# A change to a kernel

A Trainium2 kernel in raw Bass. Each change is traced through the code before it is run; then its result is given, and at the end why.

## The inputs

The reference program's inputs, by name, type and shape:

~~~text
L0_attn_a_x_in: float32 [8, 512, 128]
L0_attn_a_W_in: float32 [128, 256]
L0_attn_a_W_x: float32 [128, 160]
L0_attn_a_W_dt: float32 [128, 128]
L0_attn_a_b_dt: float32 [128]
L0_attn_a_A_log: float32 [128, 16]
L0_attn_a_D_param: float32 [128]
L0_attn_a_W_out: float32 [128, 128]
L0_attn_a_ln_g: float32 [128]
L0_attn_a_ln_b: float32 [128]
L0_attn_b_Wq: float32 [128, 128]
L0_attn_b_Wk: float32 [128, 128]
L0_attn_b_Wv: float32 [128, 128]
L0_attn_b_Wo: float32 [128, 128]
L0_attn_b_bo: float32 [128]
L0_ffn_w_gate: float32 [352, 128]
L0_ffn_w_up: float32 [352, 128]
L0_ffn_w_down: float32 [128, 352]
L1_attn_a_Wq: float32 [128, 1024]
L1_attn_a_Wk: float32 [128, 1024]
L1_attn_a_Wv: float32 [128, 1024]
L1_attn_a_Wo: float32 [1024, 128]
L1_attn_a_Wf: float32 [128, 16]
L1_attn_a_bf: float32 [16]
L1_attn_a_Wg: float32 [128, 1024]
L1_attn_a_qnw: float32 [1024]
L1_attn_a_knw: float32 [1024]
L1_attn_a_onw: float32 [64]
L1_attn_a_kconv_w: float32 [1024, 4]
L1_attn_a_vconv_w: float32 [1024, 4]
L1_attn_b_qkv_w: float32 [384, 128]
L1_attn_b_qkv_b: float32 [384]
L1_attn_b_out_w: float32 [128, 128]
L1_attn_b_out_b: float32 [128]
L1_ffn_weight: float32 [128, 128]
~~~

## The kernel

This version passes the check below. Parts that the changes do not touch are left out, as marked.

~~~python
from collections import namedtuple
from contextlib import ExitStack
import concourse.bass as bass
from concourse import mybir
F32 = mybir.dt.float32
BF16 = mybir.dt.bfloat16
I32 = mybir.dt.int32
ALU = mybir.AluOpType
ACT = mybir.ActivationFunctionType
AX_X = mybir.AxisListType.X
P = 128
D = 128
B = 8
T = 512
NT = T // P
N_STATE = 16
FF = 352
FQ = 16
FB = FF // FQ
KF = 3
HEADS_A = 16
DH_A = 64
GA = HEADS_A // 2
TAPS = 4
WIN = 2
# ... lines 26 to 28 left out
DH_B = D // HEADS_B
ROPE_ROWS = len(ROPE_ORDER) * DH_B
LATE = 2
# ... lines 32 to 38 stand in the diff
EXP_MASK = 0x7F800000
STEP = 2.0 ** 22
ROUND = 1.5 * STEP
ABOVE = 1.0 + 2.0 ** -21
# ... lines 43 to 60 left out
    def sb(self, name, shape, dt=F32):
        return self.stack.enter_context(self.nc.sbuf_tensor(f"{self.name}_{name}", shape, dt))
    def ps(self, name, shape, dt=F32):
        return self.stack.enter_context(self.nc.psum_tensor(f"{self.name}_ps_{name}", shape, dt))
    def sems(self, names):
        found = {n: self.nc.alloc_semaphore(f"{self.name}_{n}") for n in names.split()}
        self.used += found.values()
        return named(**found)
# ... lines 69 to 79 left out
def pipeline_pairs(engine, step, number=B):
# ... lines 81 to 120 left out
                def widen(k):
                    pe.wait_ge(s.fine, k + 1)
                    pe.wait_ge(s.kept, B)
                    pe.wait_ge(s.sq, B)
                    for j in range(HALF):
                        rows = slice(32 * j, 32 * j + 32)
                        pe.matmul(wide[HALF * k + j][:, :], w.rowsel[rows, :], fine[k][rows, :], start=True, stop=True).then_inc(s.wide, 1)
# ... lines 128 to 183 left out
def prepare_weights(nc, w, X):
    with Stage(nc, "prep") as st:
        nblk = (2 * KF * P + FF) // FQ
        raw = st.sb("raw", [P, nblk, FQ])
        amax = st.sb("amax", [P, nblk])
        scale = st.sb("scale", [P, nblk])
        inv = st.sb("inv", [P, nblk])
        xn = st.sb("xn", [P, nblk, FQ])
        above = st.sb("above", [P, nblk])
        mag = st.sb("mag", [P, nblk, FQ])
        q = st.sb("q", [P, nblk, FQ])
        prod = [st.ps(f"prod{k}", [P, P]) for k in range(2)]
        bias_ps = st.ps("bias", [P, 1])
        tr = [st.ps(f"tr{k}", [P, 512]) for k in range(3)]
        s = st.sems("zero load x step quant prod copied tr trc act")
        with st.block() as block:
# ... lines 200 to 214 left out
            def _(dve):
# ... lines 216 to 220 left out
                    dve.wait_ge(s.step, n)
# ... lines 222 to 228 stand in the diff
                step(dve.tensor_reduce(amax[:, :], raw[:, :, :], AX_X, ALU.max, apply_absolute_value=True))
                step(dve.tensor_scalar(scale[:, :], amax[:, :], 1.0 / 6.0, 1e-12, ALU.mult, ALU.max))
                step(dve.tensor_scalar(above[:, :], amax[:, :], ABOVE / 6.0, ABOVE * 1e-12, ALU.mult, ALU.max))
# ... lines 232 to 279 left out
def ssm_stages(nc, w, X, XN):
    with Stage(nc, "ssm") as outer:
# ... lines 282 to 402 left out
        with Stage(nc, "scan") as st:
            PAIRS = N_STATE // 2
# ... lines 405 to 508 left out
                    def gate(m):
                        pool.wait_ge(s.ysum, m + 1)
                        pool.tensor_tensor(DX[:, m, :], DX[:, m, :], SZ[:, m, :], ALU.mult).then_inc(s.gated, 1)
# ... lines 512 to 535 left out
                    def widen(k):
                        pe.wait_ge(s.fine, k + 1)
                        for j in range(HALF):
                            rows = slice(32 * j, 32 * j + 32)
                            pe.matmul(wide[HALF * k + j][:, :], w.rowgain[rows, :], fine[k][rows, :], start=True, stop=True).then_inc(s.wide, 1)
# ... lines 541 to 573 left out
def ffn0_stages(nc, w, X):
    XB = P // FQ
    PAIRS = B // 2
    def widen(t, n):
        return t.rearrange("p (n o) -> p n o", o=1).broadcast_to([P, t.shape[1], n])
    with Stage(nc, "ffn") as outer:
        XQ = outer.sb("xq", [P, B, T])
        with Stage(nc, "fx") as st:
            TOK = 2 * NT
            NB = TOK * XB
            RING = 3
# ... lines 585 to 588 left out
            amax, normed, above, inv, both = (st.sb(n, [P, PAIRS, NB]) for n in ("amax", "normed", "above", "inv", "both"))
            size, mag, tot, q, xq = ([st.sb(f"{n}{k}", [P, NB, FQ]) for k in range(2)] for n in ("size", "mag", "tot", "q", "xq"))
            s = st.sems("cent sq lnv rough var v1 v2 rstd amax normed above inv both xn size mag tot q xq back out")
            with st.block() as block:
# ... lines 593 to 628 left out
                    def sizes(k):
                        act.wait_ge(s.xn, k + 1)
                        act.wait_ge(s.mag, max(k - 1, 0))
                        act.wait_ge(s.tot, max(k - 1, 0))
                        act.activation(size[k % 2][:, :, :], cps[(PAIRS + k) % RING][:, :, :], ACT.Abs, scale=STEP).then_inc(s.size, 1)
# ... lines 634 to 652 left out
                    def maxima(k):
                        dve.wait_ge(s.sq, TOK * (k + 1))
                        dve.tensor_reduce(amax[:, k, :], cps[k % RING][:, :, :], AX_X, ALU.max, apply_absolute_value=True).then_inc(s.amax, 1)
                    def tokens(t):
                        return t[:, :, :].rearrange("p k (t a) -> p (k t) a", t=TOK)
# ... lines 658 to 678 left out
                    def scaled(k):
                        xn = cps[(PAIRS + k) % RING][:, :, :]
                        dve.wait_ge(s.both, 1)
                        dve.wait_ge(s.cent, PAIRS + k + 1)
                        dve.tensor_tensor(xn, xn, widen(both[:, k, :], FQ), ALU.mult).then_inc(s.xn, 1)
                    def total(k):
                        dve.wait_ge(s.size, k + 1)
                        dve.wait_ge(s.q, max(k - 1, 0))
                        dve.tensor_scalar(mag[k % 2][:, :, :], size[k % 2][:, :, :], ROUND, None, ALU.max).then_inc(s.mag, 1)
                        dve.wait_ge(s.mag, k + 1)
                        dve.tensor_tensor(tot[k % 2][:, :, :], mag[k % 2][:, :, :], cps[(PAIRS + k) % RING][:, :, :], ALU.add).then_inc(s.tot, 1)
# ... lines 690 to 699 left out
                def _(pool):
                    for k in range(PAIRS):
                        pool.wait_ge(s.tot, k + 1)
                        pool.wait_ge(s.xq, max(k - 1, 0))
                        pool.tensor_tensor(q[k % 2][:, :, :], tot[k % 2][:, :, :], mag[k % 2][:, :, :], ALU.subtract).then_inc(s.q, 1)
                        pool.wait_ge(s.q, k + 1)
                        pool.wait_ge(s.back, max(2 * k - 2, 0))
# ... lines 707 to 858 stand in the diff
        uT = st.sb("uT", [P, T])
        V = st.sb("v", [P, NT, P + 1])
        AT = [st.sb(f"at{k}", [P, T - k * P]) for k in range(NT)]
# ... lines 862 to 864 left out
        ups, vps = st.ps("u", [P, T]), st.ps("v", [P, NT, P])
        aps = [st.ps(f"a{k}", [P, T]) for k in range(2)]
        yps = [st.ps(f"y{k}", [P, P + 1]) for k in range(2)]
        tps = st.ps("t", [P, T])
        s = st.sems("ones xc u v uc vc a ac mask y rs ri yt t x")
        with st.block() as block:
            def turn(pe, i, t):
                pe.wait_ge(s.yt, NT * i + t + 1)
                pe.wait_ge(s.x, i)
                pe.transpose(tps[:, t * P:(t + 1) * P], YT[t % 2][:, :], w.ident[:, :]).then_inc(s.t, 1)
# ... lines 875 to 936 left out
def norm_ffn1_stage(nc, w, X, out=None):
    HALF = B // 2
    with Stage(nc, "sf") as st:
# ... lines 940 to 947 left out
        with st.block() as block:
# ... lines 949 to 959 left out
                def widen(k):
                    pe.wait_ge(s.fine, k + 1)
                    pe.wait_ge(s.scaled, HALF * k)
                    for j in range(HALF):
                        rows = slice(32 * j, 32 * j + 32)
                        m = pe.matmul(rps[j][:, :], w.rowsel[rows, :], fine[k][rows, :], start=True, stop=True)
                    m.then_inc(s.wide, 1)
# ... lines 967 to 1037 left out
            if out is not None:
                @block.sync
                def _(sp):
                    for b in range(0, B, 2):
                        sp.wait_ge(s.x, b + 2)
# ... lines 1043 to 1058 stand in the diff
        NC, CR, MHL = held.nc, held.cr, held.mhl
        s = st.sems("ones zero made f ab e ln mn ng cum hi r1 mid r2 lo put")
        with st.block() as block:
            @block.sync
            def _(sp):
                sp.dma_start(held.vec[:, :, :], w.vecg_dram.rearrange("g p c -> p g c")).then_inc(held.loaded, 16)
# ... lines 1065 to 1070 stand in the diff
                sp.dma_start(ncum_rows, NC[:, :, :]).then_inc(held.stored, 16)
# ... lines 1072 to 1087 left out
            def _(dve):
# ... lines 1089 to 1107 left out
                dve.wait_ge(s.hi, 1)
                dve.tensor_tensor(r1[:, :], cum[:, :], NC[:, 0, :], ALU.subtract).then_inc(s.r1, 1)
                dve.wait_ge(s.r1, 1)
                dve.tensor_copy(NC[:, 1, :], r1[:, :]).then_inc(s.mid, 1)
                dve.wait_ge(s.mid, 1)
# ... lines 1113 to 1124 stand in the diff
    CUT = T // FOLD
    ENDING = U // WIN + 2
    rows_dram = nc.dram_tensor("rms_rows", (U // WIN + 4, 96, CUT), F32, kind="Internal").ap()
    roots_dram = rows_dram.rearrange("j (r s) c -> j r (s c)", s=FOLD)
    def real(u):
        return 0 <= u < U
    def seen(u, each=1):
        return each * min(max(u, 0), U)
# ... lines 1133 to 1139 left out
    with Stage(nc, "fu") as st:
        wp, wo, vec = held.wp, held.wo, held.vec
# ... lines 1142 to 1152 left out
        DS = st.sb("ds", [P, 2, T - P])
        RB, RO = st.sb("rb", [P, 2, T]), [st.sb(f"ro{k}", [P, T]) for k in range(2)]
        QN = [st.sb(f"qn{k}", [P, T]) for k in range(3)]
        KN = [st.sb(f"kn{k}", [P, T]) for k in range(3)]
        QM = [st.sb(f"qm{k}", [P, T], BF16) for k in range(2)]
# ... lines 1158 to 1164 stand in the diff
        VAR, ROOT, STEP1, STEP2 = (st.sb(n, [96, CUT]) for n in ("var", "root", "step1", "step2"))
        R = [st.sb(f"r{k}", [96, CUT]) for k in range(2)]
# ... lines 1167 to 1175 stand in the diff
            return 1 if a % 2 == 1 and a < AHEAD - NEAR else 0
# ... lines 1177 to 1205 left out
        with st.block() as block:
            @block.sync
# ... lines 1208 to 1213 stand in the diff
                        n, g = divmod(u, GA)
                        sp.wait_ge(s.sc, seen(u - 2, 3))
# ... lines 1216 to 1221 stand in the diff
                        for j in range(2):
                            for h in range(2):
                                row = ROWS * j + 2 * (u % WIN) + h
                                sp.dma_start(RB[head(h), j, :], roots_dram[u // WIN, row:row + 1, :].broadcast_to([64, T])).then_inc(s.rb, 16)
# ... lines 1226 to 1248 left out
                for k in range(3):
# ... lines 1250 to 1255 stand in the diff
                def scores(b, blocks):
                    k, q, cr = KN[b % 3], QN[b % 3], CR[b % 3]
# ... lines 1258 to 1264 left out
                    for t, at in blocks:
                        for j in range(2):
                            for h in range(2):
# ... lines 1268 to 1280 stand in the diff
                                m = pe.matmul(mps[:, h, at + t * P + 64 * j:at + t * P + 64 * j + 64], w.past2[head(h), j, :], w.eye2[head(h), 0, 0:64], start=False, stop=(j == 1 and t == blocks[-1][0]))
                    m.then_inc(s.mx, 1)
# ... lines 1283 to 1295 left out
                for i in range(-AHEAD, U + OUT + 3):
# ... lines 1297 to 1307 left out
                    if real(a):
                        n, g = divmod(a, GA)
                        pe.wait_ge(s.q2, a)
                        pe.matmul(sps[:, 0, :], wp[:, g, 0, :], XN[:, n, :], start=True, stop=True).then_inc(s.qp, 1)
                    if real(b):
                        pe.wait_ge(s.ml, b + 1)
                        for t in range(NT):
                            k = pe.transpose(mps[:, 1, :].bitcast(BF16)[:, t * P:(t + 1) * P], MHL[:, t, :, :].rearrange("p h c -> p (h c)"), w.identb[:, :])
# ... lines 1316 to 1322 stand in the diff
                    if real(e):
# ... lines 1324 to 1334 left out
                    if real(b):
                        pe.wait_ge(s.qn, b + 1)
                        pe.wait_ge(s.kn, b + 1)
                        pe.wait_ge(crs[b % 3], 32 * (b // 3 + 1))
                        pe.wait_ge(s.q2, seen(a + 1))
                        pe.wait_ge(s.sg, seen(c + 1))
                        scores(b, ((0, 0),))
# ... lines 1342 to 1348 stand in the diff
                    if real(p):
                        pe.wait_ge(s.vc, seen(f + 1))
                        pe.wait_ge(s.ex, 3 * p + 3)
                        pe.wait_ge(s.nc, p)
                        values(p)
                    if real(b):
# ... lines 1355 to 1361 stand in the diff
                        pe.wait_ge(s.q2, d + 1)
# ... lines 1363 to 1374 left out
                    if real(b):
# ... lines 1376 to 1382 stand in the diff
                act.wait_ge(held.loaded, 16 * (GA + 2))
                for i in range(-AHEAD, U + OUT + 1):
# ... lines 1385 to 1393 left out
                    def sums():
# ... lines 1395 to 1462 left out
                    if real(u):
                        act.wait_ge(s.mx, seen(u - 1, 3))
                        act.wait_ge(s.qn, u + 1)
                        act.activation(QM[u % 2][:, :], QN[u % 3][:, :], ACT.Copy).then_inc(s.qm, 1)
                        act.wait_ge(s.kn, u + 1)
# ... lines 1468 to 1473 stand in the diff
                def output(o):
                    dve.wait_ge(s.gated, o + 1)
                    dve.wait_ge(ros[o % 2], 32 * (o // 2 + 1))
                    dve.wait_ge(s.wo, o // 2)
# ... lines 1478 to 1485 left out
                def begin(i):
# ... lines 1487 to 1489 left out
                    dve.tensor_scalar(ROOT[r, :].bitcast(I32), VAR[r, :].bitcast(I32), 1, 0x7fffffff, ALU.logical_shift_right, ALU.bitwise_xor).then_inc(s.bits, 1)
# ... lines 1491 to 1496 stand in the diff
                    def tap(a, j, k, at, before, done):
                        dve.wait_ge(before, a + 1)
                        w = 3 + TAPS * k + TAPS - 1 - j
                        acc = KV[:, at, j:T]
# ... lines 1501 to 1512 stand in the diff
                        tap(a, 2, 0, place(a), s.k1, s.k2)
# ... lines 1514 to 1519 left out
                    if real(e):
                        tap(e, 1, 1, 1, s.tapv, s.v1)
                        tap(e, 2, 1, 1, s.v1, s.v2)
# ... lines 1523 to 1529 stand in the diff
                        means(v)
                    if real(a):
                        dve.wait_ge(s.thk, a + 1)
                        dve.wait_ge(s.kn, seen(a - KR + 1))
# ... lines 1534 to 1536 left out
                    if real(u):
                        dve.wait_ge(s.rb, 64 * (u + 1))
                        dve.wait_ge(s.set, 4)
                        dve.wait_ge(s.sc, seen(u - 2, 3))
                        dve.wait_ge(s.qm, seen(u - 2))
                        dve.wait_ge(s.qc, u + 1)
# ... lines 1543 to 1550 stand in the diff
# ... lines 1551 to 1610 left out
        parts = [outer.sb(n, [P, 2, B, T], BF16) for n in ("hi", "mid", "lo")]
# ... lines 1612 to 1617 left out
        for j, part in ((0, qp), (1, kp)):
# ... lines 1619 to 1627 left out
        comps, sums = st.ps("b", [P, 2, T]), st.ps("s", [P, 2, T])
        rb, rot, d1 = ([st.sb(f"{n}{k}", [P, 2, T]) for k in range(2)] for n in ("rb", "rot", "d1"))
        sq, cl, ln = (st.sb(n, [P, 2, T]) for n in ("sq", "cl", "ln"))
        s = st.sems("main comp v vc ra rb rot sq ss cl ln r un hi d1 mid lo put put0")
        def real(n):
            return 0 <= n < B
# ... lines 1634 to 1732 left out
def rope_attend(nc, w, X, XN, V, parts_dram, stack, first, parts, un):
    ROWS = ROPE_ROWS
    PAIRS = HEADS_B // 2
    GROUPS = HEADS_B // 4
    STEPS = GROUPS * NT
    U = 2 * STEPS
# ... lines 1739 to 1741 left out
    with Stage(nc, "rt") as st:
# ... lines 1743 to 1750 left out
        RING = 3
# ... lines 1752 to 1754 left out
        tps = fps[:, :].rearrange("p (t a b) -> p t a b", t=NT, a=4)
# ... lines 1756 to 1845 left out
                def turn(g):
                    pe.wait_ge(s.osb, g + 1)
                    pe.wait_ge(s.ot, g)
                    if g % GROUPS == 0:
                        pe.wait_ge(s.x, g // GROUPS)
                    for t in range(NT):
                        m = pe.transpose(tps[:, t, :, :].rearrange("p a b -> p (a b)"), osb[g % 2][:, t * P:(t + 1) * P], w.ident[:, :])
                    m.then_inc(s.t, 1)
# ... lines 1854 to 1921 left out
                def turned(n):
                    dve.wait_ge(s.t2, n + 1)
                    dve.wait_ge(s.f, n)
                    dve.tensor_copy(otc[:, :], fps[:, :]).then_inc(s.otc, 1)
                def residual(n):
                    dve.wait_ge(s.f, n + 1)
                    dve.scalar_tensor_tensor(X[:, n, :], fps[:, :], w.bias1[:, 0:1], X[:, n, :], ALU.add, ALU.add).then_inc(s.x, 1)
# ... lines 1929 to 1954 left out
def hybrid_kernel(nc, d, out, stop=99):
    Stage.opened.clear()
    with Stage(nc, "w") as st:
        X = st.sb("X", [P, B, T])
        XN = st.sb("XN", [P, B, T])
        tiles = {}
        loads = []
        def tile(name, dt=F32, dram=None):
            src = d[dram or name]
            t = st.sb(name, list(src.shape), dt)
            idx = tuple(slice(None) for _ in src.shape)
# ... lines 1966 to 1980 stand in the diff
        prepare_weights(nc, w, X)
# ... lines 1982 to 1991 left out
        lo, hi = stop if isinstance(stop, tuple) else (0, stop)
# ... lines 1993 to 1996 left out
def constants():
    import numpy as np
    bf = mybir.dt.np(BF16)
    eye = np.eye(P, dtype=np.float32)
    rows = np.where(np.arange(P) % 32 == 0, 1.0, 0.0)[:, None]
    c = {"ones_mean": np.full((P, P), 1.0 / D, np.float32), "center": (eye - 1.0 / D).astype(np.float32),
         "rowsel": (rows * np.ones((1, P))).astype(np.float32), "ident": eye, "identb": eye.astype(bf), "neg": np.full((P, P), -1.0, np.float32)}
    head, low = np.arange(P) // DH_A, np.arange(P) % DH_A
    sums, outs = np.zeros((P, WIN, 32), np.float32), np.zeros((P, WIN, 32), np.float32)
    c["seld"] = np.zeros((P, 2, WIN, 32), np.float32)
    for u in range(WIN):
        for h in range(2):
            sums[head == h, u, 2 * u + h] = 1.0 / DH_A
# ... lines 2010 to 2018 stand in the diff
    future = np.where(r[None, :] > r[:, None], -1e30, 0.0).astype(np.float32)
    c["mask2"] = np.stack([future[low], future[64 + low]], axis=1).astype(bf)
# ... lines 2021 to 2028 left out
    inv = (np.float32(1.0) / np.float32(1250.0) ** (np.arange(half, dtype=np.float32) / np.float32(half))).astype(np.float32)
# ... lines 2030 to 2043 left out
    wf = np.zeros((D, 2, 32), np.float32)
    for k in range(2):
        wf[:, k, HEADS_A * k:HEADS_A * k + HEADS_A] = i["L1_attn_a_Wf"]
    bf = np.concatenate([i["L1_attn_a_bf"]] * B)
# ... lines 2048 to 2054 left out
    cols = [i["L1_attn_a_qnw"].reshape(GA, P, 1), i["L1_attn_a_knw"].reshape(GA, P, 1), np.broadcast_to(onw[None, :, None], (GA, P, 1)),
            i["L1_attn_a_kconv_w"].reshape(GA, P, TAPS), i["L1_attn_a_vconv_w"].reshape(GA, P, TAPS)]
# ... lines 2057 to 2078 left out
~~~

## The check

Each version is built for the chip and then run in the instruction-level simulator with its race detector on. The run must end, and the outputs must be finite and agree with the reference within bounds. A version can fail by a data race, a semaphore race, a deadlock, NaN or inf, wrong values, a read of memory that it has not written, or a refusal by the build. The simulator fills memory that was never written with NaN and refuses most reads of bytes that still belong to an earlier tile.

## Change 1, to the kernel above

~~~diff
--- before.py
+++ after.py
@@ -32,7 +32,7 @@
 EXP_D, EXP_A, EXP_B, EXP_G, EXP_E, EXP_C = 9.557909280388952, -16.7478739225984, 247.29594496008946, 17499.974169242923, -28150.28595142394, 4.583029329376204e-05
 LOAD_FIRST = 16 * 4 * len(ROPE_ORDER)
 EARLY = ("vecs", "wk0", "wq0", "wv0", "wo0T", "outT", "alog", "ffnT", "ident", "center", "ones_mean", "rowsel")
-LATER = ("rowgain", "win", "wx", "wbc", "wdt", "wout", "neg", "wf", "selq", "selk", "selo", "seld", "pick", "eye2", "mask2", "past2", "identb", "qk1", "v1",
+LATER = ("rowgain", "win", "wx", "wbc", "wdt", "wout", "neg", "wf", "selq", "selk", "selo", "seld", "eye2", "mask2", "past2", "identb", "qk1", "v1",
          "bqk", "cos", "sin", "ones_dh")
 LN_EPS = 1e-5
 RMS_EPS = 1e-6
@@ -222,7 +222,7 @@
                 for k in range(2):
                     pad = (k * KF + 2) * P // FQ
                     dve.memset(raw[FF - 2 * P:P, pad:pad + P // FQ, :], 0.0).then_inc(s.zero, 1)
-                for k, v in enumerate((LN_EPS, RMS_EPS, 1.0, 10.397207708399179, -ROUND, ROUND, ABOVE * 1e-12)):
+                for k, v in enumerate((LN_EPS, RMS_EPS, 1.0, 10.397207708399179)):
                     dve.memset(w.consts[:, k:k + 1], v)
                 dve.wait_ge(s.zero, 2)
                 dve.wait_ge(s.load, 16 * 5)
@@ -707,152 +707,138 @@
                         pool.tensor_tensor(xq[k % 2][:, :, :], q[k % 2][:, :, :], widen(above[:, k, :], FQ), ALU.mult).then_inc(s.xq, 1)
                     pool.wait_ge(s.xq, PAIRS)
         with Stage(nc, "fh") as st:
-            PAIRS, LAG = NT * B // 2, 2
-            gps = st.ps("g", [P, 2, T])
-            ups = st.ps("u", [P, 2, T])
-            tps = [st.ps(f"t{k}", [P, KF, P]) for k in range(2)]
-            yps = [st.ps(f"y{k}", [P, T]) for k in range(2)]
-            gt, size, mag, tot = ([st.sb(f"{n}{k}", [P, 2, FB, FQ]) for k in range(2)] for n in ("gt", "size", "mag", "tot"))
-            h = [st.sb(f"h{k}", [P, 2, FB, FQ]) for k in range(3)]
-            q, hq = ([st.sb(f"{n}{k}", [P, FB, FQ]) for k in range(NT)] for n in ("q", "hq"))
+            G = NT * B
+            LAG = 2
+            gps = [st.ps(f"g{k}", [P, FF]) for k in range(2)]
+            ups = [st.ps(f"u{k}", [P, FB, FQ]) for k in range(4)]
+            tps = st.ps("t", [P, KF, P])
+            yps = st.ps("y", [P, T])
+            gt, q, hq = ([st.sb(f"{n}{k}", [P, FB, FQ]) for k in range(NT)] for n in ("gt", "q", "hq"))
+            size, mag, tot = ([st.sb(f"{n}{k}", [P, 2, FB, FQ]) for k in range(2)] for n in ("size", "mag", "tot"))
             amax, above, inv = ([st.sb(f"{n}{k}", [P, 2, FB]) for k in range(4)] for n in ("amax", "above", "inv"))
             HT = [st.sb(f"ht{k}", [P, KF, T]) for k in range(2)]
-            s = st.sems("g u gt h amax above inv xn size over mag tot q hq t ht y x")
-            LEAST = w.least.rearrange("p (k o) -> p k o", o=1).broadcast_to([P, 2, FB])
+            s = st.sems("g u gt h amax above inv xn size mag tot q hq t ht y x")
             flat = "p a q -> p (a q)"
-            rows = "p e a q -> p e (a q)"
-            blocks = "p e a q -> p (e a) q"
-            def real(k):
-                return 0 <= k < PAIRS
+            def real(j):
+                return 0 <= j < G
             with st.block() as block:
                 @block.tensor
                 def _(pe):
                     def tokens(j):
                         return XQ[:, j // NT, j % NT * P:(j % NT + 1) * P]
-                    def gates(k):
-                        pe.wait_ge(s.gt, k)
-                        for e in range(2):
-                            i = pe.matmul(gps[:, e, 0:FF], tokens(2 * k + e), w.gate[:, :], start=True, stop=True)
-                        i.then_inc(s.g, 1)
-                    def ups_of(k):
-                        pe.wait_ge(s.h, k)
-                        for e in range(2):
-                            i = pe.matmul(ups[:, e, 0:FF], tokens(2 * k + e), w.up[:, :], start=True, stop=True)
-                        i.then_inc(s.u, 1)
+                    def gate(j):
+                        pe.wait_ge(s.gt, max(j - 1, 0))
+                        pe.matmul(gps[j % 2][:, :], tokens(j), w.gate[:, :], start=True, stop=True).then_inc(s.g, 1)
+                    def up(j):
+                        pe.wait_ge(s.tot, max(j - 3, 0))
+                        pe.matmul(ups[j % 4][:, :, :].rearrange(flat), tokens(j), w.up[:, :], start=True, stop=True).then_inc(s.u, 1)
                     def turn(j):
                         pe.wait_ge(s.hq, j + 1)
-                        pe.wait_ge(s.ht, max(2 * j - 2, 0))
+                        pe.wait_ge(s.ht, 2 * j)
                         for c in range(KF):
                             cols = min(P, FF - c * P)
-                            i = pe.transpose(tps[j % 2][0:cols, c, :], hq[j % NT][:, c * P // FQ:(c * P + cols) // FQ, :].rearrange(flat), w.ident[:, :])
+                            i = pe.transpose(tps[0:cols, c, :], hq[j % NT][:, c * P // FQ:(c * P + cols) // FQ, :].rearrange(flat), w.ident[:, :])
                         i.then_inc(s.t, 1)
                     def down(m):
                         pe.wait_ge(s.ht, 2 * NT * (m + 1))
-                        pe.wait_ge(s.x, max(m - 1, 0))
+                        pe.wait_ge(s.x, m)
                         for c in range(KF):
-                            inner = min(P, FF - c * P)
-                            i = pe.matmul(yps[m % 2][:, :], w.down[0:inner, c, :], HT[m % 2][0:inner, c, :], start=(c == 0), stop=(c == KF - 1))
+                            rows = min(P, FF - c * P)
+                            i = pe.matmul(yps[:, :], w.down[0:rows, c, :], HT[m % 2][0:rows, c, :], start=(c == 0), stop=(c == KF - 1))
                         i.then_inc(s.y, 1)
-                    gates(0)
-                    ups_of(0)
-                    gates(1)
-                    for k in range(PAIRS + LAG + 1):
-                        if real(k + 1):
-                            ups_of(k + 1)
-                        if k > LAG and (k - LAG) % 2 == 0:
-                            down((k - LAG) // 2 - 1)
-                        if real(k - LAG):
-                            turn(2 * (k - LAG))
-                        if real(k + 2):
-                            gates(k + 2)
-                        if real(k - LAG):
-                            turn(2 * (k - LAG) + 1)
+                    for j in range(2):
+                        gate(j)
+                        up(j)
+                    for k in range(-1, G // 2 + LAG):
+                        for e in range(2):
+                            if real(2 * (k - LAG) + e):
+                                turn(2 * (k - LAG) + e)
+                            if k >= 0 and real(2 * k + 2 + e):
+                                up(2 * k + 2 + e)
+                        for e in range(2):
+                            if real(2 * k + 4 + e):
+                                gate(2 * k + 4 + e)
+                        if k > LAG and (k - LAG) % 2 == 1:
+                            down((k - LAG) // 2)
                 @block.scalar
                 def _(act):
-                    def gated(k):
-                        act.wait_ge(s.g, k + 1)
-                        act.wait_ge(s.h, max(k - 1, 0))
-                        act.activation(gt[k % 2][:, :, :, :].rearrange(rows), gps[:, :, 0:FF], ACT.Silu).then_inc(s.gt, 1)
+                    def gated(j):
+                        act.wait_ge(s.g, j + 1)
+                        act.wait_ge(s.h, max(j - NT + 1, 0))
+                        act.activation(gt[j % NT][:, :, :].rearrange(flat), gps[j % 2][:, :], ACT.Silu).then_inc(s.gt, 1)
+                    def sized(j):
+                        act.wait_ge(s.xn, j + 1)
+                        act.wait_ge(s.mag, max(j // 2 - 1, 0))
+                        act.activation(size[j // 2 % 2][:, j % 2, :, :], ups[j % 4][:, :, :], ACT.Abs, scale=STEP).then_inc(s.size, 1)
                     def turned(j):
                         m, t = divmod(j, NT)
                         act.wait_ge(s.t, j + 1)
                         act.wait_ge(s.y, max(m - 1, 0))
-                        act.activation(HT[m % 2][:, 0:2, t * P:(t + 1) * P], tps[j % 2][:, 0:2, :], ACT.Copy).then_inc(s.ht, 1)
-                        act.activation(HT[m % 2][0:FF - 2 * P, 2, t * P:(t + 1) * P], tps[j % 2][0:FF - 2 * P, 2, :], ACT.Copy).then_inc(s.ht, 1)
-                    def sized(k):
-                        act.wait_ge(s.xn, k + 1)
-                        act.wait_ge(s.over, max(k - 1, 0))
-                        act.activation(size[k % 2][:, :, :, :], h[k % 3][:, :, :, :], ACT.Abs, scale=STEP).then_inc(s.size, 1)
-                    def over(k):
-                        act.wait_ge(s.size, k + 1)
-                        act.wait_ge(s.q, max(2 * k - 2, 0))
-                        act.activation(mag[k % 2][:, :, :, :], size[k % 2][:, :, :, :], ACT.Relu, bias=w.below_round).then_inc(s.over, 1)
-                    def limited(k):
-                        act.wait_ge(s.over, k + 1)
-                        act.activation(mag[k % 2][:, :, :, :], mag[k % 2][:, :, :, :], ACT.Identity, bias=w.at_round).then_inc(s.mag, 1)
-                    gated(0)
-                    for k in range(PAIRS + LAG):
-                        if real(k + 1):
-                            gated(k + 1)
-                        if real(k - LAG):
-                            turned(2 * (k - LAG))
-                        if real(k):
-                            sized(k)
-                            over(k)
-                        if real(k - LAG):
-                            turned(2 * (k - LAG) + 1)
-                        if real(k):
-                            limited(k)
+                        act.activation(HT[m % 2][:, 0:2, t * P:(t + 1) * P], tps[:, 0:2, :], ACT.Copy).then_inc(s.ht, 1)
+                        act.activation(HT[m % 2][0:FF - 2 * P, 2, t * P:(t + 1) * P], tps[0:FF - 2 * P, 2, :], ACT.Copy).then_inc(s.ht, 1)
+                    for k in range(-1, G // 2 + LAG):
+                        for part, j in ((gated, 2 * k + 2), (turned, 2 * (k - LAG)), (sized, 2 * k)):
+                            for e in range(2):
+                                if real(j + e):
+                                    part(j + e)
                 @block.vector
                 def _(dve):
-                    def product(k):
-                        dve.wait_ge(s.gt, k + 1)
-                        dve.wait_ge(s.u, k + 1)
-                        dve.wait_ge(s.tot, max(k - 2, 0))
-                        dve.tensor_tensor(h[k % 3][:, :, :, :].rearrange(rows), gt[k % 2][:, :, :, :].rearrange(rows), ups[:, :, 0:FF], ALU.mult).then_inc(s.h, 1)
-                    def maxima(k):
-                        dve.wait_ge(s.h, k + 1)
-                        dve.tensor_reduce(amax[k % 4][:, :, :].rearrange("p e a -> p (e a)"), h[k % 3][:, :, :, :].rearrange(blocks), AX_X, ALU.max, apply_absolute_value=True).then_inc(s.amax, 1)
+                    def product(j):
+                        h = ups[j % 4][:, :, :].rearrange(flat)
+                        dve.wait_ge(s.gt, j + 1)
+                        dve.wait_ge(s.u, j + 1)
+                        dve.tensor_tensor(h, gt[j % NT][:, :, :].rearrange(flat), h, ALU.mult).then_inc(s.h, 1)
+                    def maxima(j):
+                        dve.wait_ge(s.h, j + 1)
+                        dve.tensor_reduce(amax[j // 2 % 4][:, j % 2, :], ups[j % 4][:, :, :], AX_X, ALU.max, apply_absolute_value=True).then_inc(s.amax, 1)
                     def scales(k):
                         r = k % 4
-                        dve.wait_ge(s.amax, k + 1)
+                        dve.wait_ge(s.amax, 2 * k + 2)
                         dve.wait_ge(s.hq, max(2 * k - 6, 0))
-                        dve.scalar_tensor_tensor(above[r][:, :, :], amax[r][:, :, :], ABOVE / 6.0, LEAST, ALU.mult, ALU.max).then_inc(s.above, 1)
+                        dve.tensor_scalar(above[r][:, :, :], amax[r][:, :, :], ABOVE / 6.0, ABOVE * 1e-12, ALU.mult, ALU.max).then_inc(s.above, 1)
                         dve.wait_ge(s.above, k + 1)
                         dve.reciprocal(inv[r][:, :, :], above[r][:, :, :]).then_inc(s.inv, 1)
-                    def scaled(k):
-                        hk = h[k % 3][:, :, :, :].rearrange(blocks)
-                        dve.wait_ge(s.inv, k + 1)
-                        dve.tensor_tensor(hk, hk, widen(inv[k % 4][:, :, :].rearrange("p e a -> p (e a)"), FQ), ALU.mult).then_inc(s.xn, 1)
-                    def total(k):
-                        dve.wait_ge(s.mag, k + 1)
+                    def scaled(j):
+                        dve.wait_ge(s.inv, j // 2 + 1)
+                        dve.tensor_tensor(ups[j % 4][:, :, :], ups[j % 4][:, :, :], widen(inv[j // 2 % 4][:, j % 2, :], FQ), ALU.mult).then_inc(s.xn, 1)
+                    def sizes(k):
+                        dve.wait_ge(s.size, 2 * k + 2)
                         dve.wait_ge(s.q, max(2 * k - 2, 0))
-                        dve.tensor_tensor(tot[k % 2][:, :, :, :], mag[k % 2][:, :, :, :], h[k % 3][:, :, :, :], ALU.add).then_inc(s.tot, 1)
-                    def residual(m):
+                        dve.tensor_scalar(mag[k % 2][:, :, :, :], size[k % 2][:, :, :, :], ROUND, None, ALU.max).then_inc(s.mag, 1)
+                    def total(j):
+                        dve.wait_ge(s.mag, j // 2 + 1)
+                        dve.tensor_tensor(tot[j // 2 % 2][:, j % 2, :, :], mag[j // 2 % 2][:, j % 2, :, :], ups[j % 4][:, :, :], ALU.add).then_inc(s.tot, 1)
+                    for k in range(G // 2 + 1):
+                        both = (2 * k, 2 * k + 1) if k < G // 2 else ()
+                        for j in both:
+                            product(j)
+                        if k:
+                            sizes(k - 1)
+                            total(2 * k - 2)
+                            total(2 * k - 1)
+                        for j in both:
+                            maxima(j)
+                        if both:
+                            scales(k)
+                        for j in both:
+                            scaled(j)
+                        m = (k - 4) // 2
+                        if k >= 5 and k % 2 == 1:
+                            dve.wait_ge(s.y, m + 1)
+                            dve.tensor_tensor(X[:, m, :], X[:, m, :], yps[:, :], ALU.add).then_inc(s.x, 1)
+                    for m in range((G // 2 - 5) // 2 + 1, B):
                         dve.wait_ge(s.y, m + 1)
-                        dve.tensor_tensor(X[:, m, :], X[:, m, :], yps[m % 2][:, :], ALU.add).then_inc(s.x, 1)
-                    for k in range(PAIRS):
-                        product(k)
-                        maxima(k)
-                        scales(k)
-                        if k >= 5 and k % 2 == 1:
-                            residual((k - 5) // 2)
-                        scaled(k)
-                        if k:
-                            total(k - 1)
-                    total(PAIRS - 1)
-                    for m in range((PAIRS - 5) // 2 + 1, B):
-                        residual(m)
+                        dve.tensor_tensor(X[:, m, :], X[:, m, :], yps[:, :], ALU.add).then_inc(s.x, 1)
                 @block.gpsimd
                 def _(pool):
-                    for j in range(2 * PAIRS):
-                        pool.wait_ge(s.tot, j // 2 + 1)
+                    for j in range(G):
+                        pool.wait_ge(s.tot, j + 1)
                         pool.wait_ge(s.hq, max(j - NT + 1, 0))
                         pool.tensor_tensor(q[j % NT][:, :, :], tot[j // 2 % 2][:, j % 2, :, :], mag[j // 2 % 2][:, j % 2, :, :], ALU.subtract).then_inc(s.q, 1)
                         pool.wait_ge(s.q, j + 1)
                         pool.wait_ge(s.t, max(j - NT + 1, 0))
                         pool.tensor_tensor(hq[j % NT][:, :, :], q[j % NT][:, :, :], widen(above[j // 2 % 4][:, j % 2, :], FQ), ALU.mult).then_inc(s.hq, 1)
-                    pool.wait_ge(s.hq, 2 * PAIRS)
+                    pool.wait_ge(s.hq, G)
 def linear_attention_stage(nc, w, X, XN):
     with Stage(nc, "la") as st:
         xc = st.sb("xc", [P, T])
@@ -1043,16 +1029,17 @@
                         sp.dma_start(out[:, b:b + 2, :], X[:, b:b + 2, :]).then_inc(s.put, 16)
                     sp.wait_ge(s.put, 16 * B // 2)
 def forgetting_attention_stages(nc, w, X, XN):
+    ncum_dram = nc.dram_tensor("ncum", (P, T), F32, kind="Internal").ap()
     ncum_rows = nc.dram_tensor("ncum_rows", (P, KF, T), BF16, kind="Internal").ap()
     with Stage(nc, "fa") as outer:
-        loaded, stored = outer.sems("loaded stored")
+        loaded, stored, kept = outer.sems("loaded stored kept")
         held = named(
             wp=outer.sb("wp", [P, GA, 4, P]), wo=outer.sb("wo", [P, GA, P]), vec=outer.sb("vec", [P, GA, 3 + 2 * TAPS]), nc=outer.sb("nc", [P, KF, T], BF16), cr=[outer.sb(f"cr{k}", [P, T], BF16) for k in range(3)], mhl=outer.sb("mhl", [P, NT, 2, DH_A], BF16),
-            loaded=loaded, stored=stored,
+            loaded=loaded, stored=stored, kept=kept,
         )
-        forget_gates(nc, w, XN, ncum_rows, held)
-        forget_units(nc, w, X, XN, ncum_rows, held)
-def forget_gates(nc, w, XN, ncum_rows, held):
+        forget_gates(nc, w, XN, ncum_dram, ncum_rows, held)
+        forget_units(nc, w, X, XN, ncum_dram, ncum_rows, held)
+def forget_gates(nc, w, XN, ncum_dram, ncum_rows, held):
     with Stage(nc, "fg") as st:
         fps = st.ps("f", [P, T])
         ab, e, ln, mn, ng, cum, r1, r2, ones = (st.sb(n, [P, T]) for n in ("ab", "e", "ln", "mn", "ng", "cum", "r1", "r2", "ones"))
@@ -1065,6 +1052,8 @@
                 for g in range(GA):
                     sp.dma_start(held.wp[:, g, :, :], w.wp_dram[g]).then_inc(held.loaded, 16)
                 sp.dma_start(held.wo[:, :, :], w.woa_dram.rearrange("g p c -> p g c")).then_inc(held.loaded, 16)
+                sp.wait_ge(s.cum, 1)
+                sp.dma_start(ncum_dram, cum[:, :]).then_inc(held.kept, 16)
                 sp.wait_ge(s.hi, 1)
                 sp.wait_ge(s.mid, 1)
                 sp.wait_ge(s.lo, 1)
@@ -1113,12 +1102,13 @@
                 dve.tensor_tensor(r2[:, :], r1[:, :], NC[:, 1, :], ALU.subtract).then_inc(s.r2, 1)
                 dve.wait_ge(s.r2, 1)
                 dve.tensor_copy(NC[:, 2, :], r2[:, :]).then_inc(s.lo, 1)
-def forget_units(nc, w, X, XN, ncum_rows, held):
+def forget_units(nc, w, X, XN, ncum_dram, ncum_rows, held):
     U = B * GA
     AHEAD = 4 * WIN
     OUT = WIN + 2
     NEAR = 2
     KR, VR, NR = 7, 3, 6
+    LOWEST = -3.0e38
     THIRDS = ((0, slice(0, P)), (1, slice(P, 320)), (3, slice(320, T)))
     ROWS = 2 * WIN
     FOLD = 32 // ROWS
@@ -1158,7 +1148,8 @@
         KM = [st.sb(f"km{k}", [P, T], BF16) for k in range(2)]
         CR, MHL = held.cr, held.mhl
         RR = st.sb("rr", [P, T], BF16)
-        nm = st.sb("nm", [P, NT, 2])
+        top = st.sb("top", [P, NT, 2])
+        NB = [st.sb(f"nb{k}", [P, 2, T]) for k in range(2)]
         SG = st.sb("sg", [P, T])
         OG = [st.sb(f"og{k}", [P, T]) for k in range(2)]
         MS = st.sb("ms", [96, T])
@@ -1167,9 +1158,10 @@
         kvps, sps, mps = (st.ps(n, [P, 2, T]) for n in ("kv", "s", "m"))
         nps, ssps = st.ps("n", [P, T]), st.ps("ss", [P, T])
         s = st.sems("set kp vp tapk tapv k1 k2 k3 v1 v2 v3 thk thv sk sv vt vc qp qc q2 kk sa so dsq msq mso fold bits ya yb yc yd y1 ye yf yg yh yi r rb ro0 ro1 put "
-                    "cr0 cr1 cr2 qn kn qm km mx red hi ml rt rr sc ex pv d1 d2 ds n2 nc gp tg sg gated og wo x")
+                    "cr0 cr1 cr2 nb0 nb1 qn kn qm km mx red hi ml rt rr sc ex pv d1 d2 ds n2 nc gp tg sg gated og wo x")
         crs = (s.cr0, s.cr1, s.cr2)
         ros = (s.ro0, s.ro1)
+        nbs = (s.nb0, s.nb1)
         def head(h):
             return slice(64 * h, 64 * h + 64)
         def place(a):
@@ -1208,6 +1200,7 @@
             def _(sp):
                 sp.wait_ge(held.loaded, 16 * (GA + 2))
                 sp.wait_ge(held.stored, 16)
+                sp.wait_ge(held.kept, 16)
                 for i in range(-AHEAD, U + OUT + 2):
                     u = i + 2
                     if real(u):
@@ -1216,6 +1209,9 @@
                         for h in range(2):
                             row = HEADS_A * n + 2 * g + h
                             sp.dma_start(CR[u % 3][64 * h:64 * h + KF, :], ncum_rows[row, :, :]).then_inc(crs[u % 3], 16)
+                        row = HEADS_A * n + 2 * g
+                        sp.wait_ge(s.red, seen(u - 1, 2 * NT))
+                        sp.dma_start(NB[u % 2][:, :, :], ncum_dram[row:row + 2, :].rearrange("(o h) t -> o h t", o=1).broadcast_to([P, 2, T])).then_inc(nbs[u % 2], 16)
                         sp.wait_ge(s.put, 16 * (u // WIN + 1))
                         sp.wait_ge(s.qn, u)
                         sp.wait_ge(s.kn, u)
@@ -1250,6 +1246,7 @@
                     sp.wait_ge(crs[k], 32 * len(range(k, U, 3)))
                 sp.wait_ge(s.rb, 64 * U)
                 for k in range(2):
+                    sp.wait_ge(nbs[k], 16 * U // 2)
                     sp.wait_ge(ros[k], 32 * len(range(k, U, 2)))
             @block.tensor
             def _(pe):
@@ -1268,13 +1265,9 @@
                                 m = pe.matmul(sps[:, h, at + 64 * j:at + 64 * j + 64], w.mask2[head(h), j, :], w.eye2[head(h), 0, 0:64], start=False, stop=(j == 1 and t == blocks[-1][0]))
                     m.then_inc(s.sc, 1)
                 def maximum(u, blocks):
-                    cr = CR[u % 3]
                     for t, at in blocks:
                         for h in range(2):
                             pe.matmul(mps[:, h, at:at + (t + 1) * P], QM[u % 2][head(h), t * P:(t + 1) * P], KM[u % 2][head(h), 0:(t + 1) * P], start=(at == 0), stop=False)
-                    for t, at in blocks:
-                        for h in range(2):
-                            pe.matmul(mps[:, h, at:at + (t + 1) * P], w.pick[head(h), :], cr[head(h), 0:(t + 1) * P], start=False, stop=False)
                     for t, at in blocks:
                         for j in range(2):
                             for h in range(2):
@@ -1316,7 +1309,7 @@
                         k.then_inc(s.rt, 1)
                     if real(o) and o % 2:
                         g = o % GA
-                        pe.wait_ge(s.red, seen(b + 1, 4))
+                        pe.wait_ge(s.red, seen(b + 1, 2 * NT))
                         pe.wait_ge(s.og, o + 1)
                         pe.matmul(mps[:, 0, :], wo[:, g - 1, :], OG[0][:, :], start=True, stop=False)
                         pe.matmul(mps[:, 0, :], wo[:, g, :], OG[1][:, :], start=False, stop=True).then_inc(s.wo, 1)
@@ -1342,7 +1335,6 @@
                     if real(m):
                         pe.wait_ge(s.qm, m + 1)
                         pe.wait_ge(s.km, m + 1)
-                        pe.wait_ge(crs[m % 3], 32 * (m // 3 + 1))
                         pe.wait_ge(s.rr, seen(b + 1))
                         pe.wait_ge(s.x, seen(o + 1) // 2)
                         maximum(m, ((3, 0),))
@@ -1355,7 +1347,7 @@
                         pe.wait_ge(s.ex, 3 * b + 1)
                         scores(b, ((1, 0), (3, 3 * P)))
                     if real(m):
-                        pe.wait_ge(s.red, 4 * m + 1)
+                        pe.wait_ge(s.red, 2 * NT * m + 2)
                         maximum(m, ((0, 0), (2, P)))
                     k = d % WIN
                     if real(d):
@@ -1376,7 +1368,7 @@
                         pe.wait_ge(s.ex, 3 * b + 2)
                         scores(b, ((2, 0),))
                     if real(m):
-                        pe.wait_ge(s.red, 4 * m + 3)
+                        pe.wait_ge(s.red, 2 * NT * m + 6)
                         maximum(m, ((1, 0),))
             @block.scalar
             def _(act):
@@ -1468,6 +1460,11 @@
                         act.activation(KM[u % 2][:, :], KN[u % 3][:, :], ACT.Copy).then_inc(s.km, 1)
             @block.vector
             def _(dve):
+                def greatest(u, t, at):
+                    cols = (t + 1) * P
+                    for h in range(2):
+                        sums = mps[:, h, at:at + cols]
+                        dve.tensor_tensor_reduce(sums, sums, NB[u % 2][:, h, 0:cols], 1.0, LOWEST, ALU.add, ALU.max, top[:, t, h:h + 1]).then_inc(s.red, 1)
                 def gate(c):
                     dve.wait_ge(s.tg, c + 1)
                     dve.scalar_tensor_tensor(SG[:, :], SG[:, :], 1.0, sps[:, 1, :], ALU.add, ALU.mult).then_inc(s.sg, 1)
@@ -1491,6 +1488,7 @@
                     if j >= ENDING:
                         newton(dve, j, r)
                 dve.wait_ge(held.loaded, 16 * (GA + 2))
+                dve.wait_ge(held.kept, 16)
                 for i in range(-AHEAD, U + 1):
                     a, e, m, b, c, o, u = i + AHEAD, i + NEAR, i + 1, i, i - OUT, i - OUT - 1, i + 2
                     q, v = windows(i - 1) if i % WIN == 1 else (None, None)
@@ -1501,12 +1499,12 @@
                         dve.scalar_tensor_tensor(acc, kvps[:, at, 0:T - j], vec[:, a % GA, w:w + 1], acc, ALU.mult, ALU.add).then_inc(done, 1)
                     if real(b):
                         dve.wait_ge(s.mx, 3 * b + 3)
-                        dve.tensor_reduce(nm[:, 1, :], mps[:, :, 0:2 * P], AX_X, ALU.max, negate=True).then_inc(s.red, 1)
-                        dve.wait_ge(s.red, 4 * b + 4)
+                        greatest(b, 1, 0)
+                        dve.wait_ge(s.red, 2 * NT * (b + 1))
                         dve.wait_ge(s.rt, b)
-                        dve.tensor_copy(MHL[:, :, :, 3], nm[:, :, :]).then_inc(s.hi, 1)
+                        dve.scalar_tensor_tensor(MHL[:, :, :, 3], top[:, :, :], -2.0, top[:, :, :], ALU.mult, ALU.add).then_inc(s.hi, 1)
                         dve.wait_ge(s.hi, b + 1)
-                        dve.tensor_tensor(MHL[:, :, :, 4], nm[:, :, :], MHL[:, :, :, 3], ALU.subtract).then_inc(s.ml, 1)
+                        dve.scalar_tensor_tensor(MHL[:, :, :, 4], top[:, :, :], -1.0, MHL[:, :, :, 3], ALU.mult, ALU.subtract).then_inc(s.ml, 1)
                     if real(a):
                         tap(a, 1, 0, place(a), s.tapk, s.k1)
                     if real(a):
@@ -1523,7 +1521,8 @@
                     if real(m):
                         dve.wait_ge(s.mx, 3 * m + 1)
                         dve.wait_ge(s.ml, m)
-                        dve.tensor_reduce(nm[:, 3, :], mps[:, :, :], AX_X, ALU.max, negate=True).then_inc(s.red, 1)
+                        dve.wait_ge(nbs[m % 2], 16 * (m // 2 + 1))
+                        greatest(m, 3, 0)
                     if real(e):
                         tap(e, 3, 1, 1, s.v2, s.v3)
                     if v is not None:
@@ -1543,8 +1542,8 @@
                         dve.scalar_tensor_tensor(QN[u % 3][:, :], Q[u % KR][:, :], qw[:, u % GA:u % GA + 1], RB[:, 0, :], ALU.mult, ALU.mult).then_inc(s.qn, 1)
                     if real(m):
                         dve.wait_ge(s.mx, 3 * m + 2)
-                        dve.tensor_reduce(nm[:, 0, :], mps[:, :, 0:P], AX_X, ALU.max, negate=True).then_inc(s.red, 1)
-                        dve.tensor_reduce(nm[:, 2, :], mps[:, :, P:T], AX_X, ALU.max, negate=True).then_inc(s.red, 1)
+                        greatest(m, 0, 0)
+                        greatest(m, 2, P)
                     if real(e):
                         dve.wait_ge(s.thv, e + 1)
                         dve.wait_ge(s.vt, max(e - 1, 0))
@@ -1966,15 +1965,15 @@
             tiles[name] = t
             loads.append((src, t[idx]))
         for name in EARLY + LATER:
-            tile(name, BF16 if name in ("pick", "eye2", "mask2", "past2", "identb") else F32)
+            tile(name, BF16 if name in ("eye2", "mask2", "past2", "identb") else F32)
         for name, shape in (("u0", [P, P]), ("vo0", [P, P]), ("bias1", [P, 1]), ("gate", [P, FF]), ("up", [P, FF]), ("down", [P, KF, P]),
-                            ("decay", [P, N_STATE]), ("signT", [P, P]), ("consts", [P, 7])):
+                            ("decay", [P, N_STATE]), ("signT", [P, P]), ("consts", [P, 4])):
             tiles[name] = st.sb(name, shape)
         consts, vecs = tiles["consts"], tiles["vecs"]
-        eps_ln, eps_rms, one, half30, below_round, at_round, least = (consts[:, k:k + 1] for k in range(7))
+        eps_ln, eps_rms, one, half30 = (consts[:, k:k + 1] for k in range(4))
         sems = st.sems("early loaded passed")
         w = named(
-            **tiles, early=sems.early, loaded=sems.loaded, passed=sems.passed, early_count=len(EARLY), early_loads=loads[:len(EARLY)], loads=loads[len(EARLY):], xT_dram=d["xT"], eps_ln=eps_ln, eps_rms=eps_rms, one=one, half30=half30, below_round=below_round, at_round=at_round, least=least, ln_b=vecs[:, 8:9],
+            **tiles, early=sems.early, loaded=sems.loaded, passed=sems.passed, early_count=len(EARLY), early_loads=loads[:len(EARLY)], loads=loads[len(EARLY):], xT_dram=d["xT"], eps_ln=eps_ln, eps_rms=eps_rms, one=one, half30=half30, ln_b=vecs[:, 8:9],
             gate_dram=d["gate_w"], up_dram=d["up_w"], down_dram=d["down_w"], selbc_dram=d["selbc"], wp_dram=d["wp"], vecg_dram=d["vecg"],
             woa_dram=d["woa"],
         )
@@ -2010,9 +2009,6 @@
             outs[head == h, u, 2 * WIN * h + u] = 0.25 / DH_A
             c["seld"][:, h, u, 2 * WIN * h + u] = 1.0
     c["selq"], c["selk"], c["selo"] = sums, (0.25 * sums).astype(np.float32), outs
-    pick = np.zeros((P, P), np.float32)
-    pick[low < 3] = 1.0
-    c["pick"] = pick.astype(bf)
     hd = np.arange(P) // DH_B
     c["ones_dh"] = (hd[:, None] == hd[None, :]).astype(np.float32)
     r = np.arange(P)
~~~

### Trace

**Step 1. The diff in order.**
- `LATER`, `tile(...)`, `constants()`: `pick` goes, and its weight tile with it.
- `prepare_weights`, `consts`: 7 columns become 4; `below_round`, `at_round`, `least` go.
- `fh`: PSUM becomes `gps` ×2, `ups` ×4, one `tps`, one `yps`. `h` goes and the product is made in place in `ups`. `mag` moves from ACT to DVE; `over` goes; `xn`, `tot`, `size`, `h`, `amax` count differently.
- `forgetting_attention_stages`, `forget_gates`: new `ncum_dram`, semaphore `kept`, a DMA out of `cum`.
- `forget_units`: `nm` becomes `top`; new `NB[2]`, `nb0 nb1`; the `w.pick` matmuls and the `crs[m % 3]` wait go. `greatest` replaces four reduces, so `red` counts 8 per unit instead of 4.

**Step 2. Removed names.** Printed uses of `w.below_round`, `w.at_round`, `w.least` and `w.pick` were in removed code. The four memsets fill columns 0 to 3, which `eps_ln` to `half30` name. Unseen lines are not judged.

**Step 3. fh space and operands.** `gps` is 352 × 4 = 1408 B, `ups` 22 × 16 × 4 = 1408 B, `tps` 1536 B, `yps` 2048 B. One bank each makes 2 + 4 + 1 + 1 = 8. SBUF falls: 12 × 1408 + 6 × 2816 = 33792 against 42240. `tensor_tensor(h, gt, h)`, `scaled` and `total` each have one PSUM input and one from SBUF, within the Trainium skill's limit of one PSUM tensor input per VectorE instruction (PSUM page). GpSimd touches only `tot`, `mag`, `q`, `above`, `hq`, all SBUF.

**Step 4. fh reuse.** Is a bank of `ups` rewritten early? `up(j)` waits `s.tot >= j - 3`, so `total(j-4)` is done. That total follows `mag`, hence `size`, hence `xn`, hence the maxima. For j = 4 the value is 1. PE, DVE and ACT never meet there: ACT's `sized(j)` waits `xn >= j + 1`, and DVE next touches the bank in `total(j)`, behind `s.size >= 2k + 2`.
- `gate(j)` waits `gt >= j - 1`, so `gated(j-2)` has read the bank.
- `gt[j % 4]` waits `h >= j - 3`, which is product j−4.
- `size[k % 2]`: `mag >= k - 1` means `sizes(k-2)` is done.
- `mag` and `tot`: `q >= 2k - 2` covers the whole of pair k−2.
- `above[k % 4]`: `hq >= 2k - 6` covers pair k−4.
- `tps`: `ht >= 2j`, with two increments per `turned`. `yps`: `x >= m`. `HT[m % 2]`: `y >= m - 1`.
Each count equals the number of increments up to the last reader.

**Step 5. fh order by hand.** PE begins gate 0, up 0, gate 1, up 1; k = −1 gives gates 2, 3 (`gt >= 1, 2`). At k = 0 come up 2, 3 and gates 4, 5. At k = 1 up 4 waits `tot >= 1`: DVE reaches `total(0)` at its k = 1 after products 2 and 3, whose ups went out at k = 0, and after sized 0 and 1 from ACT's k = 0. At k = 2 PE issues turn 0, up 6 (`tot >= 3`), turn 1 (`ht >= 2`). ACT at k = 2 first does gated 6, 7 (`h >= 3, 4`, from DVE's k = 1), then turned 0. `total(2)` at DVE's k = 2 needs sized 2, 3 from ACT's k = 1. No cycle appears.

`down(0)` stands at k = 3, after turns 2 and 3, so `ht >= 8` can be met. DVE's first residual is at k = 5, before PE's `down(1)` at k = 5 needs `x >= 1`. At the end, PE's k = 17 runs turns 30, 31 and `down(7)`; DVE does m = 0 to 5 at odd k up to 15, then range(6, 8). Every residual is added once.

**Step 6. `red` counts.** Order on DVE is block 3 (8m + 2), blocks 0 and 2 (8m + 6), then block 1 next iteration (8m + 8). PE waits `2 * NT * m + 2`, then `+ 6`, and `seen(b + 1, 2 * NT)` before the `wo` matmuls: each matches. Before `maximum(m, ((3, 0),))` it waits `rr`, which lies behind the `rt` transposes and so behind `ml`, which lies behind `red >= 8(b + 1)`.

Do DVE's in-place writes disturb accumulation? The next group starts with `start=(at == 0)`, which clears the bits of the bank; block 2 at P then overwrites and `past2` adds. DVE writes change no bits by the Trainium skill's PSUM page. `mps[:, h, ...]` is one bank per h, and the waits cover both h.

**Step 7. `top` and MHL.** `scalar_tensor_tensor(MHL[..3], top, -2.0, top, mult, add)` gives −top; the second gives −top − hi. That is the former negated maximum. The reads wait `red >= 2 * NT * (b + 1)`, needed since the Trainium skill says a VectorE read after write needs a semaphore. `top[:, 3, :]` is rewritten only after `s.ml >= m`. Inputs start at partition 0 throughout.

**Step 8. `NB`.** Its rows `ncum_dram[row:row + 2]` with row = 16n + 2g are the same heads whose three bf16 parts `pick` summed; `r1 = cum - NC[:, 0]` shows `NC` splits `cum`. So the maximum agrees closely. Is `NB[u % 2]` overwritten early? SP waits `red >= 8(u - 1)`, which finishes unit u−2, the last user of the slot; that unit had waited its own 16, so two loads never share `nbs` in flight. `greatest(m, 3, 0)` waits `16 * (m // 2 + 1)`: m = 0 gives 16, m = 63 gives 512, also SP's final wait.

Can SP's wait close a cycle? At SP's i, u = i + 2, and `red >= 8(i + 1)` comes at the head of DVE's iteration i. DVE needs `rb` for u later in that iteration, and NB of u in iteration i + 1. The `red` chain goes through PE's iteration i − 1. The RO transfers of SP lie in left-out lines and are not judged.

**Step 9. CR.** Only `scores` reads it now, behind `crs[b % 3]`; SP reloads after `s.sc >= 3(u - 2)`, which is all of unit u−3. The dropped wait belonged to the dropped reader.

**Step 10. `cum` after its stage.** `cum` is a tile of `fg`, and its DMA is not awaited there. Does anyone write those bytes before it ends? SP and DVE in `fu` wait `held.kept >= 16`. ACT waits only `held.loaded`, and the loaded DMAs do not order the later one. `cum` is the sixth 2 KiB tile of `fg`, about byte 10240 above the outer tiles. The tiles of `fu` laid there are in left-out lines. If they form a ring of [P, T], the sixth slot is first used at unit 5, by which time ACT's copies need PSUM freed by DVE's taps, behind `kept`. That remains a residue, not a finding. The DRAM read of `ncum_dram` follows SP's own `kept` wait.

**Step 11. Space in `fu`.** `NB` adds 8192 B, against 268 B freed from weights; the total cannot be formed from the printed lines.

**Step 12. Weighing.** The counts in both stages close. The riskiest new access is the DMA read of `cum` past its stage, closed for DVE by `dve.wait_ge(held.kept, 16)` and for ACT only through DVE's progress; a race there is the main alternative, space the next. The forecast is a pass.

Verdict before the run: it passes the check (chance of passing: 73 in 100).

### Result

The version passed the check. It also gave the right result on a Trainium2 chip.

## Why change 1 passed

A near version failed with a data race:

~~~text
RaceCondition: Single-core race (core 0)
WRITE(fu1_ks0) without proper synchronization with prior op READ(fg1_cum) that updates fa1_stored to 16, but this WRITE only waited on fa1_stored >= 0 since its last clear or decrement (257 increments before that are not counted). The prior op is SDMA packets on HWDGE queue of SP (qSPDynamicHW) engines 0,1,2,3,4,5,6,7,8,9,10,11,12,13,14,15 (#42 on engine 0).
Prior Instruction I-5660 :  SP DMACopy wait:S[fg1_cum]>=1 out=[dt.float32@ncum_set:[[512, 128], [1, 512]]] in=[dt.float32@fg1_cum_set:[[512, 128], [1, 512]]] queue=qSPDynamicHW mode=Copy oob_is_err=True cce_op=AluOpType.bypass single_packet=False ant_dge_precooked=True  update:S[fa1_stored]+=16
[cut]
~~~

From that version to this one:

~~~diff
--- before.py
+++ after.py
@@ -1033,8 +1033,8 @@
     ncum_rows = nc.dram_tensor("ncum_rows", (P, KF, T), BF16, kind="Internal").ap()
     with Stage(nc, "fa") as outer:
-        loaded, stored = outer.sems("loaded stored")
+        loaded, stored, kept = outer.sems("loaded stored kept")
         held = named(
             wp=outer.sb("wp", [P, GA, 4, P]), wo=outer.sb("wo", [P, GA, P]), vec=outer.sb("vec", [P, GA, 3 + 2 * TAPS]), nc=outer.sb("nc", [P, KF, T], BF16), cr=[outer.sb(f"cr{k}", [P, T], BF16) for k in range(3)], mhl=outer.sb("mhl", [P, NT, 2, DH_A], BF16),
-            loaded=loaded, stored=stored,
+            loaded=loaded, stored=stored, kept=kept,
         )
         forget_gates(nc, w, XN, ncum_dram, ncum_rows, held)
@@ -1054,5 +1054,5 @@
                 sp.dma_start(held.wo[:, :, :], w.woa_dram.rearrange("g p c -> p g c")).then_inc(held.loaded, 16)
                 sp.wait_ge(s.cum, 1)
-                sp.dma_start(ncum_dram, cum[:, :]).then_inc(held.stored, 16)
+                sp.dma_start(ncum_dram, cum[:, :]).then_inc(held.kept, 16)
                 sp.wait_ge(s.hi, 1)
                 sp.wait_ge(s.mid, 1)
@@ -1200,5 +1200,6 @@
             def _(sp):
                 sp.wait_ge(held.loaded, 16 * (GA + 2))
-                sp.wait_ge(held.stored, 32)
+                sp.wait_ge(held.stored, 16)
+                sp.wait_ge(held.kept, 16)
                 for i in range(-AHEAD, U + OUT + 2):
                     u = i + 2
@@ -1488,4 +1489,5 @@
                         newton(dve, j, r)
                 dve.wait_ge(held.loaded, 16 * (GA + 2))
+                dve.wait_ge(held.kept, 16)
                 for i in range(-AHEAD, U + 1):
                     a, e, m, b, c, o, u = i + AHEAD, i + NEAR, i + 1, i, i - OUT, i - OUT - 1, i + 2
~~~

The weakest place is the outgoing copy of `cum`. That tile belongs to the `fg` stage, and the printed lines do not wait for `sp.dma_start(ncum_dram, cum[:, :])` there, so `fu` may write the same SBUF bytes while the DMA still reads them. The passing version signals this DMA alone on `held.kept` and adds `dve.wait_ge(held.kept, 16)` before the first DVE iteration; SP waits for it too.

The near version signalled the DMA on `held.stored`, waited for 32 on SP only, and gave DVE no wait. Its message matches: I-5660 reads `fg1_cum` and updates `fa1_stored` to 16, while the write to `fu1_ks0` had "only waited on fa1_stored >= 0". SP's wait orders SP, not another engine's writes. The message does not name the writing engine; likely it is DVE or an engine that runs behind DVE's results, since DVE's wait is the only one added off SP.

The rule comes from the message, and the DMA page agrees: the completion semaphore is the ordering available; `held.loaded` counts only earlier DMAs, so it covers nothing later. No run of a version with `kept` but without DVE's wait is shown here.

The counts of `fh` and `red` also close in the code.

The trace in hindsight. The forecast was right. Step 10 decided it: it named `cum` outliving its stage and the wait on `kept`.

Its guess there fails: "the sixth slot is first used at unit 5". The message puts `fu1_ks0` on those bytes, slot 0 of its name, not a sixth slot. The ACT argument built on that guess is therefore unsupported, though the run shows the order sufficient. That layout is in left-out lines.

The other recounts hold: 33792 against 42240 bytes in `fh`, 8 banks, 8 `red` increments a unit at 8m + 2, 8m + 6 and 8m + 8, and 512 on each `nbs`. The pass settles step 11's open space total and step 8's unseen RO transfers for the build and simulator; the chip's result was right as well.

To carry over. When a change adds a DMA that reads a stage's tile and is not awaited before the stage ends, check that the engines first writing the reused bytes, not only the issuing queue, are ordered behind that DMA's full completion count.
